# A change to a kernel

A Trainium2 kernel in raw Bass. Each change is traced through the code before it is run; then its result is given, and at the end why.

## The inputs

The reference program's inputs, by name, type and shape:

~~~text
x: float32 [64, 32, 256]
ctx_1024: float32 [64, 257, 256]
mask_Bx1xSxS2_bf0: bool [64, 1, 32, 257]
L0_xattn_q_w: float32 [256, 256]
L0_xattn_q_b: float32 [256]
L0_xattn_k_w: float32 [256, 256]
L0_xattn_k_b: float32 [256]
L0_xattn_v_w: float32 [256, 256]
L0_xattn_v_b: float32 [256]
L0_xattn_o_w: float32 [256, 256]
L0_xattn_o_b: float32 [256]
L0_attn_Wq: float32 [256, 256]
L0_attn_bq: float32 [256]
L0_attn_Wk: float32 [256, 256]
L0_attn_bk: float32 [256]
L0_attn_Wv: float32 [256, 256]
L0_attn_bv: float32 [256]
L0_attn_Wo: float32 [256, 256]
L0_attn_bo: float32 [256]
L0_ffn_weight: float8_e4m3fn [256, 256]
L0_ffn_weight_scale: float32 []
L0_ffn_bias: float32 [256]
L1_xattn_w_q: float32 [256, 256]
L1_xattn_b_q: float32 [256]
L1_xattn_w_k: float32 [256, 256]
L1_xattn_b_k: float32 [256]
L1_xattn_w_v: float32 [256, 256]
L1_xattn_b_v: float32 [256]
L1_xattn_w_o: float32 [256, 256]
L1_xattn_b_o: float32 [256]
L1_attn_gate_w1: float32 [256, 64]
L1_attn_gate_b1: float32 [64]
L1_attn_gate_w2: float32 [64, 32]
L1_attn_gate_b2: float32 [32]
L1_attn_U_w: float32 [256, 32]
L1_attn_V_w: float32 [256, 32]
L1_attn_conv_w: float32 [256, 3]
L1_attn_out_w: float32 [32, 256]
L1_attn_out_b: float32 [256]
L1_ffn_router_w: float32 [256, 8]
L1_ffn_router_b: float32 [8]
L1_ffn_sw1: float32 [256, 512]
L1_ffn_sb1: float32 [512]
L1_ffn_sw2: float32 [512, 256]
L1_ffn_sb2: float32 [256]
L1_ffn_rw1: float32 [8, 256, 512]
L1_ffn_rb1: float32 [8, 512]
L1_ffn_rw2: float32 [8, 512, 256]
L1_ffn_rb2: float32 [8, 256]
~~~

## The kernel

This version passes the check below. Parts that the changes do not touch are left out, as marked.

~~~python
from contextlib import ExitStack
import numpy as np
import concourse.bass as bass
from concourse import mybir
F32 = mybir.dt.float32
F32R = mybir.dt.float32r
BF16 = mybir.dt.bfloat16
I32 = mybir.dt.int32
U8 = mybir.dt.uint8
FP8 = mybir.dt.float8e4
ALU = mybir.AluOpType
ACT = mybir.ActivationFunctionType
AX = mybir.AxisListType
B, S, D = 64, 32, 256
SK = 257
SP = SK + SK % 2
P = 128
NT = B * S // P
BT = P // S
H, DH = 16, 16
G = H // BT
L = BT
LAST = 32 + 2 * G
KC = D // P
U = 4
R, GH = 32, 64
E, HID = 8, 512
EX = E + 1
HM = HID // P
TG = 4
EPS = 1e-5
MASKED = -1e30
CAUSAL = -1e9
def build(nc, a):
    with ExitStack() as ctx:
        def sb(name, shape, dt=F32):
            return ctx.enter_context(nc.sbuf_tensor(name, shape, dt))
        def sem(name):
            return ctx.enter_context(nc.semaphore(name))
        class Scratch(ExitStack):
            def __call__(self, name, shape, dt=F32):
                return self.enter_context(nc.sbuf_tensor(name, shape, dt))
        psum = ctx.enter_context(nc.psum_tensor("psum", [P, 8, 512], F32))
# ... lines 44 to 57 left out
        chain = sem("chain")
        chained = [0]
        passed = {}
        def hold(eng, semaphore, count):
            if eng not in passed:
                passed[eng] = sem(f"passed_{len(passed)}")
            eng.wait_ge(semaphore, count)
            eng.sem_inc(passed[eng], 1)
        def link(dve, ins, n=1):
            ins.then_inc(chain, 1)
            chained[0] += 1
            dve.wait_ge(chain, chained[0])
        layers = ["xattn0", "attn0", "ffn0", "xattn1", "mix1", "moe1"]
        var_ready, sqrt_ready, rstd_ready = sem("var_ready"), sem("sqrt_ready"), sem("rstd_ready")
        def dve_variance(dve):
            mean, var, tmp = ln_mv[:, :, 0], ln_mv[:, :, 1], ln_tmp[:, 0, :]
            link(dve, nc.vector.tensor_tensor(tmp, bn_out[:, :, 1], bn_out[:, :, 4], ALU.subtract))
            link(dve, nc.vector.tensor_tensor(mean, bn_out[:, :, 1], bn_out[:, :, 4], ALU.add))
            link(dve, nc.vector.tensor_scalar(mean, mean, 0.5, None, ALU.mult))
            link(dve, nc.vector.scalar_tensor_tensor(out=tmp, in0=tmp, scalar=0.25, in1=tmp, op0=ALU.mult, op1=ALU.mult))
            link(dve, nc.vector.tensor_tensor(var, bn_out[:, :, 2], bn_out[:, :, 5], ALU.add))
            nc.vector.scalar_tensor_tensor(out=var, in0=var, scalar=1.0 / D, in1=tmp, op0=ALU.mult,
                                           op1=ALU.add).then_inc(var_ready, 1)
        def act_sqrt(act, n):
            nc.scalar.preload_act_table(ACT.Sqrt)
            act.wait_ge(var_ready, layers.index(n) + 1)
            nc.scalar.activation(ln_tmp[:, 0, :], ln_mv[:, :, 1], ACT.Sqrt, bias=eps[:, 0:1]).then_inc(sqrt_ready, 1)
        def dve_rstd(dve, n):
            dve.wait_ge(sqrt_ready, layers.index(n) + 1)
            r, s = ln_rstd[:, :], ln_tmp[:, 1, :]
            link(dve, nc.vector.reciprocal(r, ln_tmp[:, 0, :]))
            link(dve, nc.vector.scalar_tensor_tensor(out=s, in0=ln_mv[:, :, 1], scalar=eps[:, 0:1], in1=r,
                                                     op0=ALU.add, op1=ALU.mult))
            link(dve, nc.vector.tensor_tensor(s, s, r, ALU.mult))
            link(dve, nc.vector.tensor_scalar(s, s, -0.5, 1.5, ALU.mult, ALU.add))
            ins = nc.vector.tensor_tensor(r, r, s, ALU.mult)
            ins.then_inc(rstd_ready, 1)
            dve.wait_ge(rstd_ready, layers.index(n) + 1)
        def dve_normalise(t, out):
            return nc.vector.tensor_scalar(out, x[:, t, :], ln_mv[:, t, 0:1], ln_rstd[:, bass.ds(t, 1)],
                                           ALU.subtract, ALU.mult)
        class Small:
            def __init__(self, name, cross):
                self.name, self.cross = name, cross
# ... lines 102 to 121 left out
        def bank(u, k):
            return psum[:, 2 * u + k, :]
        def steps(eng, step):
            for s in range(U):
                step(lambda d: (s - d, (s - d) % U), lambda d: s - d >= 0)
            with eng.Fori(1, NT // U) as i:
                for u in range(U):
                    step(lambda d: (U * i + u - d, (u - d) % U), lambda d: True)
            for s in range(NT, NT + U):
                step(lambda d: (s - d, (s - d) % U), lambda d: s - d < NT)
        def small_tensor(pe, c):
# ... lines 133 to 139 left out
            def scores(u, r):
                nc.tensor.matmul(bank(u, r)[:, 0:D], ident_b[:], causal_b[:].unsqueeze(1).broadcast_to([P, D // S, S]),
                                 start=True, stop=False, skip_group_check=True)
                for k in range(KC):
                    for b in range(BT):
                        j = k * BT + b
                        mm = nc.tensor.matmul(bank(u, r)[:, j * S:(j + 1) * S], sm_qbd[64 * r:64 * r + 64, u, k, b, :],
                                              sm_kT[64 * r:64 * r + 64, u, k, b * S:(b + 1) * S],
                                              start=False, stop=(j == KC * BT - 1), skip_group_check=True)
                return mm
            def step(n, live):
# ... lines 151 to 166 left out
                if live(1):
                    t, u = n(1)
                    pe.wait_ge(sm["xT_ready"], first + t + 1)
                    if not (isinstance(t, int) and t < U):
                        pe.wait_ge(sm["x_updated"], first + t - U + 1)
                    if c.cross:
# ... lines 173 to 260 left out
        def spread_heads(copy, src, dst):
            for r in range(2):
                for rb in range(2):
                    v = src[64 * rb:64 * rb + 64, 0:D].rearrange("p (bb j r q) -> p r bb j q", bb=BT // 2, j=L // 2, r=2)[:, r]
                    w = dst[64 * r:64 * r + 64].rearrange("p j (bb rb) q -> p rb bb j q", rb=2)[:, rb]
                    ins = copy(w, v)
            return ins
        def small_vector(dve, c):
# ... lines 269 to 273 left out
            def step(n, live):
# ... lines 275 to 289 left out
                if live(1):
# ... lines 291 to 297 left out
                    sn3 = sm_sind[:].rearrange("p s (h d) -> p (s h) d", d=DH)
                    wide = [P, 2 * H, DH]
                    half = [P, 2 * H, DH // 2]
                    nc.vector.tensor_tensor(cs3, qk3, rope_cos[:].unsqueeze(1).broadcast_to(wide), ALU.mult).then_inc(sm["rope_parts"], 1)
                    nc.vector.tensor_tensor(sn3[:, :, 0:8], qk3[:, :, 8:16],
                                            rope_sin[:, 0:8].unsqueeze(1).broadcast_to(half), ALU.mult).then_inc(sm["rope_parts"], 1)
# ... lines 304 to 333 left out
        def spread_queries(eng, dst, src):
            return eng.tensor_tensor(
                dst.rearrange("p b (l q) -> p b l q", l=L),
                src.rearrange("p (b q) -> p b q", b=BT).unsqueeze(2).broadcast_to([P, BT, L, S]),
                head_scale[:].unsqueeze(1).unsqueeze(3).broadcast_to([P, BT, L, S]), ALU.mult)
        def pick_heads(src, rinv, dst):
            for l in range(L):
                q = slice(S * l, S * l + S)
                v = src[q].rearrange("p k (j l d) -> p l (k j) d", l=L, d=DH)[:, l]
                r = rinv[q].unsqueeze(2).broadcast_to([S, rinv.shape[1], DH])
                o = dst[q]
                if len(o.shape) == 4:
                    v, r = (z.rearrange("p (g b) d -> p g b d", g=G) for z in (v, r))
                ins = nc.vector.tensor_tensor(o, v, r, ALU.mult)
            return ins
        def row_stats(dve, t, updated, count, stats):
            hold(dve, updated, count)
            nc.vector.bn_stats(bn_out[:, t, :], x[:, t, :]).then_inc(stats, 1)
        def pool_bias(pool, norm_ready, x_biased, bias_ready, b_o, before=0):
            pool.wait_ge(bias_ready, 1)
            with pool.Fori(0, NT) as t:
                pool.wait_ge(norm_ready, before + t + 1)
                nc.gpsimd.tensor_tensor(x[:, t, :], x[:, t, :], b_o, ALU.add).then_inc(x_biased, 1)
# ... lines 357 to 364 left out
        ROUNDS = NT // U
        def ffn_weights(dve):
            dve.wait_ge(f8["weights_loaded"], 16 * 3)
            link(dve, nc.vector.tensor_copy(f8_int[:], f8_bits[:]))
            link(dve, nc.vector.tensor_scalar(f8_mag[:], f8_int[:], 127, None, ALU.bitwise_and))
            link(dve, nc.vector.tensor_scalar(f8_high[:], f8_mag[:], 120.0, None, ALU.is_ge))
            link(dve, nc.vector.scalar_tensor_tensor(out=f8_byte[:], in0=f8_high[:], scalar=-8.0, in1=f8_int[:],
                                                     op0=ALU.mult, op1=ALU.add))
            nc.vector.scalar_tensor_tensor(out=f8_w[:].rearrange("p k n -> p (k n)"), in0=f8_high[:], scalar=1.0,
                                           in1=f8_byte[:].bitcast(FP8), op0=ALU.add, op1=ALU.mult).then_inc(f8["w_ready"], 1)
# ... lines 375 to 378 left out
            def scales(i):
                for u in range(U):
                    dve.wait_ge(f8["norm_ready"], U * i + u + 1)
                    nc.vector.tensor_reduce(f8_amax[:, u:u + 1], f8_xn[:, i % 2, u, :], AX.X, ALU.max,
                                            apply_absolute_value=True).then_inc(f8["amax_ready"], 1)
                dve.wait_ge(f8["amax_ready"], U * (i + 1))
                nc.vector.tensor_scalar(f8_scale[:], f8_amax[:], 1e-12, 1.0 / 448.0, ALU.max, ALU.mult).then_inc(f8["scale_ready"], 1)
                dve.wait_ge(f8["scale_ready"], i + 1)
                nc.vector.reciprocal(f8_inv[:], f8_scale[:]).then_inc(f8["inv_ready"], 1)
                nc.vector.tensor_scalar(f8_total[:, i % 2, :], f8_scale[:], f8_ws[:, 0:1], None, ALU.mult).then_inc(f8["total_ready"], 1)
            def outputs(i):
                dve.wait_ge(f8["total_ready"], i + 1)
                for u in range(U):
                    t = U * i + u
                    dve.wait_ge(f8["out_done"], t + 1)
                    dve.wait_ge(f8["x_biased"], t + 1)
                    nc.vector.scalar_tensor_tensor(out=x[:, t, :], in0=bank(u, 1)[:, 0:D], scalar=f8_total[:, i % 2, u:u + 1],
                                                   in1=x[:, t, :], op0=ALU.mult, op1=ALU.add).then_inc(f8["x_updated"], 1)
                for u in range(U):
                    row_stats(dve, U * i + u, f8["x_updated"], U * i + u + 1, f8["stats_ready"])
# ... lines 399 to 419 left out
        def ffn_pool(pool):
            pool.wait_ge(f8["w_ready"], 1)
            for i in range(ROUNDS):
                for u in range(U):
                    t = U * i + u
                    pool.wait_ge(f8["norm_ready"], t + 1)
                    nc.gpsimd.tensor_tensor(x[:, t, :], x[:, t, :], f8_bias[:], ALU.add).then_inc(f8["x_biased"], 1)
                for u in range(U):
                    pool.wait_ge(f8["magic_ready"], U * i + u + 1)
                    v = f8_xn[:, i % 2, u, :]
                    nc.gpsimd.tensor_tensor(v, v, f8_magic[:, u, :], ALU.add).then_inc(f8["added"], 1)
# ... lines 431 to 447 left out
            def normalise(i):
                for u in range(U):
                    t = U * i + u
                    nc.scalar.activation(f8_xn[:, i % 2, u, :], x[:, t, :], ACT.Identity, bias=f8_shift[:, t:t + 1],
                                         scale=ln_rstd[:, t:t + 1]).then_inc(f8["norm_ready"], 1)
            def scale(i):
                act.wait_ge(f8["inv_ready"], i + 1)
                for u in range(U):
                    v = f8_xn[:, i % 2, u, :]
                    nc.scalar.activation(v, v, ACT.Identity, scale=f8_inv[:, u:u + 1]).then_inc(f8["scaled"], 1)
# ... lines 458 to 487 left out
        J = BT * G
# ... lines 489 to 523 left out
        def context_high(act, t, par, k):
            act.wait_ge(x1["ctx_loaded"], 16 * (t + 1))
            nc.scalar.activation(x1_cs[par][0][:, k, :], x1_ctx[:, k, :], ACT.Copy).then_inc(x1["ctx_high"], 1)
        def mask(act, t, par):
            act.wait_ge(x1["mask_loaded"], 16 * (t + 1))
            nc.scalar.activation(x1_mask[par][:, :, 0:SK], x1_mask8[:], ACT.Copy).then_inc(x1["mask_ready"], 1)
        def queries_high(act, t):
            nc.scalar.activation(x1_qhigh[:].rearrange("p h g c -> p g h c"),
                                 x1_qT[:, :, bass.ds(t * P, P)].rearrange("p g (h c) -> p g h c", h=2),
                                 ACT.Copy).then_inc(x1["q_high"], 1)
# ... lines 534 to 554 left out
        ORDER = [(0, "k0", 1, 0), (1, "k1", 1, 0), (2, "plT", 1, -1), (3, "v", 1, 0),
# ... lines 556 to 558 left out
        PIECES = len(ORDER)
        LEAD = 13
        HJ = J // 2
        STACK = 2 * 32 + HJ
        def kv_bank(n):
            return psum[:, n % 2, :]
        def place(kind, b=0):
            return next(n for n, (_, k, bb, _) in enumerate(ORDER) if (k, bb) == (kind, b))
        def kv_count(n, t):
            return PIECES // 2 * (t + 1) + n // 2 - (LEAD // 2 - n % 2)
        def kv_free(eng, n, t):
            eng.wait_ge(x1[f"kv{n % 2}_free"], kv_count(n, t))
        def kv_done(eng, n, t):
            eng.wait_ge(x1[f"kv{n % 2}_done"], kv_count(n, t))
        def kv_taken(eng, n, t):
            eng.wait_ge(x1[f"kv{n % 2}_free"], kv_count(n, t) + 1)
        def x1_tiles(eng, tile):
            tile(0, 0, False, True, True)
            with eng.Fori(0, (NT - 2) // 2) as i:
                for n in range(2):
                    tile(2 * i + (1 + n), (1 + n) % 2, True, True, True)
            tile(NT - 1, (NT - 1) % 2, True, True, False)
            tile(NT, NT % 2, True, False, False)
        def exact(out, pairs, first, last, **kw):
            for n, (v, w) in enumerate(pairs):
                mm = nc.tensor.matmul(out, v, w, start=(first and n == 0), stop=(last and n == len(pairs) - 1), **kw)
            return mm
        def parts(v, w):
            return ((v[0], w[0]), (v[0], w[1]), (v[1], w[0]))
        def x1_piece(pe, n, t, par):
            _, kind, b, whose = ORDER[n]
            ct = x1_cs[(par + 1) % 2 if whose == 1 else par]
            out = kv_bank(n)
            if kind == "k0" and b == 0:
                pe.wait_ge(x1["ctx_split"], t + 1 + 1)
            kv_free(pe, n, t)
# ... lines 595 to 598 left out
            elif kind in ("k0", "k1"):
                m = slice(int(kind[1]) * P, int(kind[1]) * P + P)
                for k in range(KC):
                    mm = exact(out[:, 0:SP], parts([w[:, k, m] for w in x1_wks], [c[:, k, b * SP:(b + 1) * SP] for c in ct]),
# ... lines 603 to 621 left out
        def x1_no_piece(pe, n, t):
            kv_free(pe, n, t)
            pe.sem_inc(x1[f"kv{n % 2}_done"], 1)
            pe.sem_inc(x1[f"kv{n % 2}_free"], 1)
        def x1_tensor(pe):
# ... lines 627 to 635 left out
            def last_key(t, h):
                kv_taken(pe, place("plT", h), t)
                nc.tensor.matmul(psum[:, 6 + h, :], x1_plT[:], x1_vlbd[:, h, :, :].rearrange("p j d -> p (j d)"),
                                 start=False, stop=True, skip_group_check=True).then_inc(x1["last_done"], 1)
            def tile(t, par, before, own, after):
                there = {-1: before, 0: own, 1: after}
                for s in range(J):
# ... lines 643 to 666 left out
                    if before if s < 3 else own:
# ... lines 668 to 672 left out
                        for c in range(2):
                            mm = nc.tensor.matmul(psum[:, 6 + b // 2, (b % 2) * D + g * 64:(b % 2) * D + (g + 1) * 64],
                                                  x1_pT[:, j % 2, c, :], x1_v[:, b % 2, c, g * 64:(g + 1) * 64],
                                                  start=(b % 2 == 0 and g == 0 and c == 0), stop=False, skip_group_check=True)
                        mm.then_inc(x1["pv_done"], 1)
                    for n, (at, _, _, whose) in enumerate(ORDER):
                        if at == s:
                            if there[whose]:
                                x1_piece(pe, n, t, par)
                            else:
                                x1_no_piece(pe, n, t)
                    if s == 4 and before:
                        last_key(t, 1)
                    if s == 12 and own:
                        pe.wait_ge(x1["vlbd_ready"], t + 1)
                        last_key(t, 0)
            x1_tiles(pe, tile)
        def x1_scalar(act):
            nc.scalar.preload_act_table(ACT.Exp)
            def take(n, t):
                _, kind, b, _ = ORDER[n]
                if kind in ("k0", "k1"):
                    m = int(kind[1])
                    hold(act, x1[f"kv{n % 2}_done"], kv_count(n, t))
                    for r in range(2):
# ... lines 698 to 705 left out
                elif kind == "vl":
                    if not (isinstance(t, int) and t < 0):
                        act.wait_ge(x1["vlbd_ready"], t + 1)
                    kv_done(act, n, t)
# ... lines 710 to 722 left out
            def tile(t, par, before, own, after):
                there = {-1: before, 0: own, 1: after}
                for s in range(J):
# ... lines 726 to 739 left out
                    for n, (at, _, _, whose) in enumerate(ORDER):
                        if at == s and there[whose]:
                            take(n, t)
            x1_tiles(act, tile)
        def x1_vector(dve):
            dve.wait_ge(x1["x_biased"], NT)
            def take(n, t):
                _, kind, b, whose = ORDER[n]
                freed = x1[f"kv{n % 2}_free"]
                if kind in ("k0", "k1"):
                    m = int(kind[1])
                    dve.wait_ge(x1["k_high"], 2 * BT * (t + whose) + 2 * b + m + 1)
                    for r in range(2):
# ... lines 753 to 776 left out
            def inverse(h, n):
                c = slice(h * HJ, (h + 1) * HJ)
                nc.vector.tensor_scalar(x1_void[:, c], x1_nmax[:, c], 1e10, 0.0, ALU.mult, ALU.mult)
                nc.vector.reciprocal(x1_rinv[:, c], x1_sum[:, c]).then_inc(x1["rinv_ready"], 1)
                dve.wait_ge(x1["rinv_ready"], 2 * n + 1)
                nc.vector.tensor_tensor(x1_rinv[:, c], x1_rinv[:, c], x1_void[:, c], ALU.add).then_inc(x1["rinv_ready"], 1)
            def heads(h, n):
                dve.wait_ge(x1["rinv_ready"], 2 * n + 2)
                dve.wait_ge(x1["last_done"], n + 1)
                c = slice(h * HJ, (h + 1) * HJ)
                pick_heads(psum[:, 6 + h:7 + h, :], x1_rinv[:, c], x1_o[:, c, :]).then_inc(x1["heads_ready"], 1)
            for n in range(LEAD, PIECES):
                if ORDER[n][3] == 1 and ORDER[n][1] != "vl":
                    take(n, -1)
            def tile(t, par, before, own, after):
                there = {-1: before, 0: own, 1: after}
                for s in range(J):
# ... lines 794 to 803 left out
                    for n, (at, _, _, whose) in enumerate(ORDER):
                        if at == s - 1 and there[whose]:
                            take(n, t)
                    if s == 0 and own:
                        take(place("vl"), t - 1)
                    if s == 3 and before:
                        dve.wait_ge(x1["exp_ready"], J * t)
                        inverse(1, 2 * t - 1)
                    if s == 4 and before:
                        heads(1, 2 * t - 1)
                    if s == 11 and own:
                        dve.wait_ge(x1["exp_ready"], J * t + HJ)
                        inverse(0, 2 * t)
                    if s == 12 and own:
                        heads(0, 2 * t)
                    if s == 15 and before:
                        n = place("out")
                        hold(dve, x1[f"kv{n % 2}_free"], kv_count(n, t) + 1)
# ... lines 822 to 825 left out
        def x1_pool_weights(pool):
            pool.wait_ge(x1["weights_loaded"], 16 * 8)
            pool.wait_ge(var_ready, layers.index("xattn1") + 1)
            for v in x1_mask:
                nc.gpsimd.memset(v[:], 0.0).then_inc(x1["zeroed"], 1)
            for v in (x1_plT, x1_vls):
                nc.gpsimd.memset(v[:].bitcast(F32), 0.0).then_inc(x1["zeroed"], 1)
            for w, (high, low) in ((x1_wk, x1_wks), (x1_wv, x1_wvs)):
                nc.gpsimd.tensor_copy(high[:], w[:]).then_inc(x1["w_split"], 1)
                pool.wait_ge(x1["w_split"], 1 if w is x1_wk else 3)
                nc.gpsimd.tensor_tensor(low[:], w[:], high[:].bitcast(F32), ALU.subtract).then_inc(x1["w_split"], 1)
        def x1_context(pool, t, par):
            high, low = x1_cs[par]
            pool.wait_ge(x1["ctx_high"], KC * (t + 1))
            nc.gpsimd.tensor_tensor(low[:], x1_ctx[:], high[:].bitcast(F32), ALU.subtract).then_inc(x1["ctx_split"], 1)
        def x1_pool(pool):
            def queries(t):
                own = x1_qT[:, :, bass.ds(t * P, P)].rearrange("p g (h c) -> p g h c", h=2)
                hold(pool, x1["q_high"], t + 1)
                nc.gpsimd.tensor_tensor(x1_qlow[:].rearrange("p h g c -> p g h c"), own, x1_qhigh[:].rearrange("p h g c -> p g h c").bitcast(F32),
                                        ALU.subtract).then_inc(x1["q_low"], 1)
            def spread(t, h):
                if h == 0:
                    pool.wait_ge(x1["q_low"], t + 1)
                for dst, src in ((x1_qh, x1_qhigh), (x1_ql, x1_qlow)):
                    shape = [P, 2 * G, L, S]
                    ins = nc.gpsimd.tensor_tensor(
                        dst[:, h].rearrange("p g b (l q) -> p (g b) l q", l=L),
                        src[:, h].rearrange("p g (b q) -> p (g b) q", b=2).unsqueeze(2).broadcast_to(shape),
                        head_scale[:].unsqueeze(1).unsqueeze(3).broadcast_to(shape), ALU.mult)
                ins.then_inc(x1["qbd_ready"], 1)
# ... lines 857 to 890 left out
        mx = {s: sem(f"mix1_{s}") for s in (
            "weights_loaded", "taps_ready", "bias_ready", "norm_ready", "xT_done", "xT_ready", "huv_done", "h_ready",
            "gate_done", "gate_ready", "sum_ready", "gu_ready", "glob_ready", "out_done", "x_biased", "x_updated", "stats_ready")}
        def turned(u):
            return psum[:, 5 + 2 * (u // 2), (u % 2) * D:(u % 2 + 1) * D]
        def mix_vector(dve):
# ... lines 897 to 905 left out
            def normalise(i):
                if i > 0:
                    dve.wait_ge(mx["xT_done"], U * i)
                for u in range(U):
                    dve_normalise(U * i + u, sm_xn[:, u, :]).then_inc(mx["norm_ready"], 1)
            normalise(0)
            for i in range(ROUNDS):
# ... lines 913 to 917 left out
                nc.vector.tensor_tensor_scan(mx_sum[on_u, :], mx_keep[on_v, :], psum[on_v, 1, :], 0.0, ALU.mult,
                                             ALU.add).then_inc(mx["sum_ready"], 1)
                dve.wait_ge(mx["gate_ready"], i + 1)
                nc.vector.tensor_tensor(mx_gu[on_u, :], psum[on_u, 1, :], mx_gate[on_u, :], ALU.mult).then_inc(mx["gu_ready"], 1)
                dve.wait_ge(mx["gu_ready"], i + 1)
# ... lines 923 to 931 left out
        def mix_tensor(pe):
            pe.wait_ge(mx["weights_loaded"], 16 * 8)
            def turn(i):
                for u in range(U):
                    pe.wait_ge(mx["norm_ready"], U * i + u + 1)
                    for k in range(KC):
                        mm = nc.tensor.transpose(turned(u)[:, k * P:(k + 1) * P], sm_xn[:, u, k * P:(k + 1) * P], ident[:])
                    mm.then_inc(mx["xT_done"], 1)
            turn(0)
            pe.wait_ge(mx["taps_ready"], 3 * KC + 4)
            for i in range(ROUNDS):
                xT = mx_xT[i % 2]
                pe.wait_ge(mx["xT_ready"], U * (i + 1))
                for k in range(KC):
                    mm = nc.tensor.matmul(psum[:, 1, :], mx_w[:, k, :], xT[:, 1, k, 1:1 + U * P], start=(k == 0), stop=(k == KC - 1))
                mm.then_inc(mx["huv_done"], 1)
                for u in range(U):
                    if i > 0:
                        pe.wait_ge(mx["x_updated"], U * (i - 1) + u + 1)
                    for k in range(KC):
                        for j in range(3):
                            nc.tensor.matmul(bank(u, 0)[:, k * P:(k + 1) * P], xT[:, j, k, u * P + j:(u + 1) * P + j],
                                             mx_taps[:, k, j, :], start=(k == 0 and j == 0), stop=False, skip_group_check=True)
                    if u == 0:
                        pe.wait_ge(mx["h_ready"], i + 1)
                        nc.tensor.matmul(psum[on_u, 3, :], mx_w2[:], mx_h[:], start=True, stop=True).then_inc(mx["gate_done"], 1)
                        if i + 1 < ROUNDS:
                            turn(i + 1)
                pe.wait_ge(mx["glob_ready"], i + 1)
                for u in range(U):
                    nc.tensor.matmul(bank(u, 0)[:, 0:D], mx_glob[on_u, u * P:(u + 1) * P], mx_wo[on_u, :], start=False, stop=True,
                                     skip_group_check=True).then_inc(mx["out_done"], 1)
        def mix_scalar(act):
            act_sqrt(act, "mix1")
            nc.scalar.preload_act_table(ACT.Sigmoid)
            act.wait_ge(mx["taps_ready"], 3 * KC + 4)
            def take(i):
                for u in range(U):
                    act.wait_ge(mx["xT_done"], U * i + (u // 2 + 1) * 2)
                    for j, (s0, s1) in enumerate(((0, S - 1), (0, S), (1, S))):
                        src = turned(u).rearrange("p (k b s) -> p k b s", k=KC, b=BT)
                        dst = mx_xT[i % 2][:, j, :, 1 + u * P:1 + (u + 1) * P].rearrange("p k (b s) -> p k b s", b=BT)
                        ins = nc.scalar.activation(dst[:, :, :, s0:s1], src[:, :, :, s0:s1], ACT.Copy)
                    ins.then_inc(mx["xT_ready"], 1)
            take(0)
            for i in range(ROUNDS):
                act.wait_ge(mx["huv_done"], i + 1)
                nc.scalar.activation(mx_h[:], psum[0:GH, 1, :], ACT.Relu, bias=mx_b1[:, 0:1]).then_inc(mx["h_ready"], 1)
                act.wait_ge(mx["gate_done"], i + 1)
                nc.scalar.activation(mx_gate[on_u, :], psum[on_u, 3, :], ACT.Sigmoid, bias=mx_b2[on_u, 0:1]).then_inc(mx["gate_ready"], 1)
                if i + 1 < ROUNDS:
                    take(i + 1)
        me_raw = sb("me_raw", [P, 2, 1024])
        me_b1 = sb("me_b1", [P, EX, HM])
        me_b2 = sb("me_b2", [EX, D])
        me_rw = sb("me_rw", [P, KC, E])
        me_rb = sb("me_rb", [P, E])
        me_before = sb("me_before", [P, E, E])
        me = {s: sem(f"moe1_{s}") for s in (
            "weights_loaded", "router_split", "norm_ready", "xT_done", "xh_ready", "xl_ready", "lT_done", "lT_ready", "logits_done", "logits_read",
            "exp_ready", "gate_ready", "gT_done", "gT_ready", "raw_loaded", "w1h", "w1_split", "w2_split",
            "up_done", "h_ready", "hh_ready", "hl_ready", "down_done", "acc_ready", "stored")}
        def split(dve, high, low, src, sem_h, count, sem_l):
            nc.vector.tensor_copy(high, src).then_inc(sem_h, 1)
            dve.wait_ge(sem_h, count)
            nc.vector.tensor_tensor(low, src, high.bitcast(F32), ALU.subtract).then_inc(sem_l, 1)
        def moe_weights(dve, e, par):
            dve.wait_ge(me["raw_loaded"], 16 * (e + 1))
            split(dve, me_wh[par][:, 0, :], me_wl[par][:, 0, :], me_raw[:, 0, :], me["w1h"], 2 * e + 1, me["w1_split"])
            split(dve, me_wh[par][:, 1, :], me_wl[par][:, 1, :], me_raw[:, 1, :], me["w1h"], 2 * e + 2, me["w2_split"])
        def moe_prep_vector(dve):
            dve.wait_ge(me["weights_loaded"], 16 * 5)
            link(dve, nc.vector.tensor_copy(me_rwh[:], me_rw[:]))
            link(dve, nc.vector.tensor_tensor(me_rwl[:], me_rw[:], me_rwh[:].bitcast(F32), ALU.subtract))
            nc.vector.memset(me_gate[:], 1.0).then_inc(me["router_split"], 1)
            dve_rstd(dve, "moe1")
            with dve.Fori(0, NT // U) as i:
                for u in range(U):
                    dve_normalise(U * i + u, sm_xn[:, u, :]).then_inc(me["norm_ready"], 1)
                for u in range(U):
                    t = U * i + u
                    dve.wait_ge(me["xh_ready"], t + 1)
                    nc.vector.tensor_tensor(me_xl[:, :, bass.ds(t * P, P)], bank(u, 0)[:, 0:D].rearrange("p (k s) -> p k s", k=KC),
                                            me_xh[:, :, bass.ds(t * P, P)].bitcast(F32), ALU.subtract).then_inc(me["xl_ready"], 1)
        def moe_gates(dve):
            dve.wait_ge(me["logits_done"], 1)
            dve.wait_ge(me["router_split"], 1)
            wide = [P, NT, E]
            link(dve, nc.vector.tensor_tensor(me_pr[:], logits(), me_rb[:].unsqueeze(1).broadcast_to(wide), ALU.add))
            link(dve, nc.vector.tensor_reduce(me_st[:], me_pr[:], AX.X, ALU.max))
            nc.vector.tensor_tensor(me_pr[:], me_pr[:], me_st[:].unsqueeze(2).broadcast_to(wide), ALU.subtract).then_inc(me["logits_read"], 1)
            dve.wait_ge(me["exp_ready"], 1)
            link(dve, nc.vector.tensor_reduce(me_st[:], me_pr[:], AX.X, ALU.add))
            link(dve, nc.vector.reciprocal(me_st[:], me_st[:]))
            link(dve, nc.vector.tensor_tensor(me_pr[:], me_pr[:], me_st[:].unsqueeze(2).broadcast_to(wide), ALU.mult))
            full = [P, NT, E, E]
            mine, other = me_pr[:].unsqueeze(3).broadcast_to(full), me_pr[:].unsqueeze(2).broadcast_to(full)
            link(dve, nc.vector.tensor_tensor(me_cmp[:], other, mine, ALU.is_equal))
            link(dve, nc.vector.tensor_tensor(me_cmp[:], me_cmp[:], me_before[:].unsqueeze(1).broadcast_to(full), ALU.mult))
            link(dve, nc.vector.tensor_tensor(me_cmp2[:], other, mine, ALU.is_gt))
            link(dve, nc.vector.tensor_tensor(me_cmp[:], me_cmp[:], me_cmp2[:], ALU.add))
            link(dve, nc.vector.tensor_reduce(me_rank[:], me_cmp[:], AX.X, ALU.add))
            link(dve, nc.vector.tensor_scalar(me_rank[:], me_rank[:], 2.0, None, ALU.is_lt))
            nc.vector.tensor_tensor(me_gate[:, :, 0:E], me_rank[:], me_pr[:], ALU.mult).then_inc(me["gate_ready"], 1)
        def logits():
            return bank(3, 1)[:, 0:NT * E].rearrange("p (t e) -> p t e", t=NT)
        def moe_prep_tensor(pe):
            pe.wait_ge(me["router_split"], 1)
            with pe.Fori(0, NT // U) as i:
                for u in range(U):
                    pe.wait_ge(me["norm_ready"], U * i + u + 1)
                    for k in range(KC):
                        mm = nc.tensor.transpose(bank(u, 0)[:, k * P:(k + 1) * P], sm_xn[:, u, k * P:(k + 1) * P], ident[:])
                    mm.then_inc(me["xT_done"], 1)
                pe.wait_ge(me["xl_ready"], U * (i + 1))
                pe.wait_ge(me["lT_ready"], 1 + i)
                for k in range(KC):
                    rows = [v[:, k, bass.ds(i * (U * P), U * P)] for v in (me_xh, me_xl)]
                    mm = exact(bank(1, 1)[0:E, :], parts([w[:, k, :] for w in (me_rwh, me_rwl)], rows), k == 0, k == KC - 1)
                mm.then_inc(me["lT_done"], 1)
            pe.wait_ge(me["lT_ready"], 1 + NT // U)
            for t in range(NT):
                mm = nc.tensor.transpose(bank(3, 1)[:, t * E:(t + 1) * E], me_lT[:, t * P:(t + 1) * P], ident[0:E, 0:E])
            mm.then_inc(me["logits_done"], 1)
        def moe_prep_scalar(act):
            act_sqrt(act, "moe1")
            act.wait_ge(me["raw_loaded"], 16)
            for m in range(2):
                nc.scalar.activation(me_wh[0][:, m, :], me_raw[:, m, :], ACT.Copy).then_inc(me["w1h"], 1)
            with act.Fori(0, NT // U) as i:
                for u in range(U):
                    t = U * i + u
                    hold(act, me["xT_done"], t + 1)
                    nc.scalar.activation(me_xh[:, :, bass.ds(t * P, P)], bank(u, 0)[:, 0:D].rearrange("p (k s) -> p k s", k=KC),
                                         ACT.Copy).then_inc(me["xh_ready"], 1)
                hold(act, me["lT_done"], i + 1)
                nc.scalar.activation(me_lT[:, bass.ds(i * (U * P), U * P)], bank(1, 1)[0:E, :], ACT.Copy).then_inc(me["lT_ready"], 1)
            act.wait_ge(me["logits_read"], 1)
            nc.scalar.activation(me_pr[:], me_pr[:], ACT.Exp).then_inc(me["exp_ready"], 1)
        NG = NT // TG
        def down_psum(gr, tau):
            return psum[:, 4 + 2 * (gr % 2) + tau // 2, (tau % 2) * D:(tau % 2) * D + D]
        def moe_experts(eng, expert):
            expert(0, 0)
            gates_turned(eng)
            with eng.Fori(0, (EX - 3) // 2) as i:
                for n in range(2):
                    expert(2 * i + (1 + n), (1 + n) % 2)
            expert(EX - 2, (EX - 2) % 2)
            expert(EX - 1, (EX - 1) % 2)
        def gates_turned(eng):
            for i in range(NT // U):
                if eng is nc.tensor:
                    if i == 0:
                        eng.wait_ge(me["h_ready"], HM * NG)
                        eng.wait_ge(me["gate_ready"], 1)
                    for u in range(U):
                        mm = nc.tensor.transpose(psum[0:EX, i, u * P:(u + 1) * P], me_gate[:, U * i + u, :], ident[:])
                    mm.then_inc(me["gT_done"], 1)
                elif eng is nc.scalar:
                    eng.wait_ge(me["gT_done"], i + 1)
                    nc.scalar.copy(me_gT[:, i * U * P:(i + 1) * U * P], psum[0:EX, i, :]).then_inc(me["gT_ready"], 1)
        def moe_tensor(pe):
            pairs = lambda vh, vl, wh, wl: ((vh, wh), (vh, wl), (vl, wh))
            def expert(e, par):
                wh, wl = me_wh[par], me_wl[par]
                last = isinstance(e, int) and e == EX - 1
                if not isinstance(e, int):
                    pe.wait_ge(me["gT_ready"], NT // U)
                pe.wait_ge(me["w1_split"], e + 1)
                for gr in range(NG):
                    done = NG * e + gr
                    toks = slice(gr * 512, (gr + 1) * 512)
                    for m in range(HM):
                        n = 0
                        for k in range(KC):
                            cols = slice(k * 512 + m * P, k * 512 + (m + 1) * P)
                            for w, v in pairs(wh[:, 0, cols], wl[:, 0, cols], me_xh[:, k, toks], me_xl[:, k, toks]):
                                mm = nc.tensor.matmul(psum[:, m, :], w, v, start=(n == 0), stop=(n == 5))
                                n += 1
                        mm.then_inc(me["up_done"], 1)
                    if gr == 0:
                        pe.wait_ge(me["w2_split"], 1 + e + 1)
                    if not isinstance(e, int) or done >= 2:
                        pe.wait_ge(me["acc_ready"], TG * (done - 1))
                    for m in range(HM):
                        pe.wait_ge(me["hl_ready"], HM * done + m + 1)
                        w2 = slice(m * D, (m + 1) * D)
                        for tau in range(TG):
                            rows = slice(tau * P, (tau + 1) * P)
                            if last and m == 0:
                                t = TG * gr + tau
                                nc.tensor.matmul(down_psum(gr, tau), me_gT[:, t * P:(t + 1) * P], me_b2[:], start=(tau % 2 == 0),
                                                 stop=False, skip_group_check=True)
                            for n, (v, w) in enumerate(pairs(me_hh[:, m, rows], me_hl[:, m, rows], wh[:, 1, w2], wl[:, 1, w2])):
                                mm = nc.tensor.matmul(down_psum(gr, tau), v, w, start=(not last and m == 0 and n == 0 and tau % 2 == 0),
                                                      stop=(m == HM - 1 and n == 2), skip_group_check=True)
                    mm.then_inc(me["down_done"], 1)
            moe_experts(pe, expert)
        def moe_scalar(act):
            nc.scalar.preload_act_table(ACT.Gelu)
            def expert(e, par):
                for gr in range(NG):
                    for m in range(HM):
                        n = HM * (NG * e + gr) + m + 1
                        hold(act, me["up_done"], 1 + n)
                        bias = me_b1[:, e, m:m + 1] if isinstance(e, int) else me_b1[:, bass.ds(e, 1), m:m + 1].rearrange("p e m -> p (e m)")
                        nc.scalar.activation(me_h[:, m, :], psum[:, m, :], ACT.Gelu, bias=bias).then_inc(me["h_ready"], 1)
            moe_experts(act, expert)
        def moe_vector(dve):
            def expert(e, par):
                for gr in range(NG):
                    for m in range(HM):
                        n = HM * (NG * e + gr) + m + 1
                        dve.wait_ge(me["h_ready"], n)
                        split(dve, me_hh[:, m, :], me_hl[:, m, :], me_h[:, m, :], me["hh_ready"], n, me["hl_ready"])
                    dve.wait_ge(me["down_done"], 1 + NG * e + gr + 1)
                    for tau in range(TG):
                        t = TG * gr + tau
                        nc.vector.scalar_tensor_tensor(out=x[:, t, :], in0=down_psum(gr, tau), scalar=me_gate[:, t, bass.ds(e, 1)],
                                                       in1=x[:, t, :], op0=ALU.mult, op1=ALU.add).then_inc(me["acc_ready"], 1)
                    if gr == 1 and not (isinstance(e, int) and e == EX - 1):
                        moe_weights(dve, e + 1, 1 - par)
            moe_gates(dve)
            moe_experts(dve, expert)
        with Scratch() as scratch:
            for c in smalls:
                c.w_qkv = scratch(f"{c.name}_w_qkv", [P, KC, 3 * D])
                c.w_o = scratch(f"{c.name}_w_o", [P, KC, D])
                c.b_qk = scratch(f"{c.name}_b_qk", [P, 2 * D])
                c.b_v = scratch(f"{c.name}_b_v", [P, KC, P])
                c.b_o = scratch(f"{c.name}_b_o", [P, D])
            sm_xT = scratch("sm_xT", [P, U, KC, P])
            sm_cT = scratch("sm_cT", [P, U, KC, P])
            sm_qk = scratch("sm_qk", [P, U, 2, D])
            sm_cosd = scratch("sm_cosd", [P, 2, D])
            sm_sind = scratch("sm_sind", [P, 2, D])
            sm_vbd = scratch("sm_vbd", [P, U, G, BT, 64])
            sm_qbd = scratch("sm_qbd", [P, U, KC, BT, P])
            sm_kT = scratch("sm_kT", [P, U, KC, P])
            sm_p = scratch("sm_p", [P, U, BT * G, S])
            sm_max = scratch("sm_max", [P, U, BT * G])
            sm_sum = scratch("sm_sum", [P, U, BT * G])
            sm_rinv = scratch("sm_rinv", [P, U, BT * G])
            sm_pT = scratch("sm_pT", [P, U, G, P])
            sm_o = scratch("sm_o", [P, U, BT * G, DH])
            sm_oT = scratch("sm_oT", [P, U, KC, BT, S])
            f8_xn = scratch("f8_xn", [P, 2, U, D])
            f8_magic = scratch("f8_magic", [P, U, D])
            f8_q = scratch("f8_q", [P, U, D], BF16)
            f8_qT = scratch("f8_qT", [P, U, KC, P], BF16)
            f8_amax = scratch("f8_amax", [P, U])
            f8_scale = scratch("f8_scale", [P, U])
            f8_inv = scratch("f8_inv", [P, U])
            f8_total = scratch("f8_total", [P, 2, U])
            f8_shift = scratch("f8_shift", [P, NT])
            f8_int = scratch("f8_int", [P, KC * D], I32)
            f8_mag = scratch("f8_mag", [P, KC * D], I32)
            f8_high = scratch("f8_high", [P, KC * D])
            f8_byte = scratch("f8_byte", [P, KC * D], U8)
        with Scratch() as scratch:
            x1_xT = scratch("x1_xT", [P, KC, U * P])
            x1_qT = scratch("x1_qT", [P, G, NT * P])
            x1_mask = [scratch(f"x1_mask{n}", [S, BT, SP], BF16) for n in range(2)]
            x1_wks = [scratch(f"x1_wk{n}", [P, KC, D], F32R) for n in ("h", "l")]
            x1_wvs = [scratch(f"x1_wv{n}", [P, KC, D], F32R) for n in ("h", "l")]
            x1_cs = [[scratch(f"x1_ctx{par}{n}", [P, KC, BT * SP + LAST], F32R) for n in ("h", "l")] for par in range(2)]
            x1_qhigh = scratch("x1_qhigh", [P, 2, G, 2 * S], F32R)
            x1_qlow = scratch("x1_qlow", [P, 2, G, 2 * S], F32R)
            x1_qh = scratch("x1_qh", [P, 2, G, 2, P], F32R)
            x1_ql = scratch("x1_ql", [P, 2, G, 2, P], F32R)
            x1_k = scratch("x1_k", [P, 2, G, SP], F32R)
            x1_v = scratch("x1_v", [P, 2, 2, D])
            x1_vls = scratch("x1_vls", [STACK, 2 * D], F32R)
            x1_vlbd = scratch("x1_vlbd", [STACK, 2, HJ, 64], F32R)
            x1_p = scratch("x1_p", [P, BT * G, SK])
            x1_nmax = scratch("x1_nmax", [P, BT * G])
            x1_sum = scratch("x1_sum", [P, BT * G])
            x1_rinv = scratch("x1_rinv", [P, BT * G])
            x1_void = scratch("x1_void", [P, BT * G])
            x1_pT = scratch("x1_pT", [P, 2, 2, P])
            x1_plT = scratch("x1_plT", [STACK, P], F32R)
            x1_o = scratch("x1_o", [P, BT * G, DH])
            x1_oT = scratch("x1_oT", [P, KC, BT, S])
        with Scratch() as scratch:
            mx_taps = scratch("mx_taps", [P, KC, 3, P])
            mx_xT = [scratch(f"mx_xT{n}", [P, 3, KC, U * P + 2]) for n in range(2)]
            mx_h = scratch("mx_h", [GH, U * P])
            mx_gate = scratch("mx_gate", [GH + R, U * P])
            mx_sum = scratch("mx_sum", [GH + R, U * P])
            mx_gu = scratch("mx_gu", [GH + R, U * P])
            mx_glob = scratch("mx_glob", [GH + R, U * P])
        with Scratch() as scratch:
            me_xh = scratch("me_xh", [P, KC, NT * P], F32R)
            me_xl = scratch("me_xl", [P, KC, NT * P], F32R)
            me_wh = [scratch(f"me_wh{n}", [P, 2, 1024], F32R) for n in range(2)]
            me_wl = [scratch(f"me_wl{n}", [P, 2, 1024], F32R) for n in range(2)]
            me_h = scratch("me_h", [P, HM, 512])
            me_hh = scratch("me_hh", [P, HM, 512], F32R)
            me_hl = scratch("me_hl", [P, HM, 512], F32R)
            me_rwh = scratch("me_rwh", [P, KC, E], F32R)
            me_rwl = scratch("me_rwl", [P, KC, E], F32R)
            me_lT = scratch("me_lT", [E, NT * P])
            me_pr = scratch("me_pr", [P, NT, E])
            me_st = scratch("me_st", [P, NT])
            me_cmp = scratch("me_cmp", [P, NT, E, E])
            me_cmp2 = scratch("me_cmp2", [P, NT, E, E])
# ... lines 1239 to 1243 left out
        def _(sp):
# ... lines 1245 to 1278 left out
            with sp.Fori(0, EX) as e:
                hold(sp, me["w2_split"], 1 + e)
                sp.dma_start(me_raw[:], a["moe1_w"][e]).then_inc(me["raw_loaded"], 16)
            for gr in range(NG):
                sp.wait_ge(me["acc_ready"], TG * (NG * (EX - 1) + gr + 1))
                sp.dma_start(out_tiles[:, TG * gr:TG * (gr + 1), :], x[:, TG * gr:TG * (gr + 1), :]).then_inc(me["stored"], 16)
            sp.wait_ge(me["stored"], 16 * NG)
        @block.tensor
# ... lines 1287 to 1300 left out
        def _(act):
            act.wait_ge(consts_loaded, 16 * 8)
            small_scalar(act, small["xattn0"])
            small_scalar(act, small["attn0"])
            ffn_scalar(act)
            x1q_scalar(act)
            x1_scalar(act)
            mix_scalar(act)
            moe_prep_scalar(act)
            moe_scalar(act)
# ... lines 1311 to 1355 left out
def layout(inputs):
    f = {k: np.asarray(v) for k, v in inputs.items()}
    out = {}
    rows = lambda w: np.ascontiguousarray(w.reshape(KC, P, -1).transpose(1, 0, 2))
    wide = lambda v: np.ascontiguousarray(np.broadcast_to(v.reshape(1, -1), (P, v.size)))
    heads = lambda w, order=range(G): np.ascontiguousarray(
        w.reshape(G, 2, 2, DH, -1)[list(order)].transpose(2, 0, 3, 1, 4).reshape(P, KC, -1))
# ... lines 1363 to 1373 left out
    for name, q, k, v, o, perm in (
# ... lines 1375 to 1383 left out
        out[f"{name}_w_o"] = heads(w[3], parity)
        out[f"{name}_b_qk"] = wide(np.concatenate([b[0][perm], b[1][perm]]))
        out[f"{name}_b_v"] = np.ascontiguousarray(np.broadcast_to(heads(b[2], parity), (P, KC, P)))
        out[f"{name}_b_o"] = wide(b[3])
    out["ffn0_w"] = rows(f["L0_ffn_weight"].view(np.uint8).T).reshape(P, KC * D)
    out["ffn0_ws"] = np.ascontiguousarray(np.broadcast_to(f["L0_ffn_weight_scale"].reshape(1, 1), (P, 1)))
    out["ffn0_bias"] = wide(f["L0_ffn_bias"])
    for n in "qkv":
        out[f"xattn1_w{n}"] = rows(f[f"L1_xattn_w_{n}"].T)
# ... lines 1393 to 1395 left out
    out["xattn1_bv"] = np.ascontiguousarray(np.broadcast_to(heads(f["L1_xattn_b_v"]), (P, KC, P)))
    out["xattn1_bo"] = wide(f["L1_xattn_b_o"])
    out["mix1_w"] = rows(np.concatenate([f["L1_attn_gate_w1"], f["L1_attn_U_w"], f["L1_attn_V_w"]], axis=1))
    out["mix1_b1"] = f["L1_attn_gate_b1"].reshape(GH, 1)
# ... lines 1400 to 1402 left out
    out["mix1_wo"] = f["L1_attn_out_w"]
    out["mix1_bo"] = wide(f["L1_attn_out_b"])
    w1 = np.concatenate([f["L1_ffn_rw1"], f["L1_ffn_sw1"][None]])
    w2 = np.concatenate([f["L1_ffn_rw2"], f["L1_ffn_sw2"][None]])
# ... lines 1407 to 1412 left out
    out["moe1_rw"] = rows(f["L1_ffn_router_w"])
    out["moe1_rb"] = wide(f["L1_ffn_router_b"])
    p = np.arange(P)
    out["ident"] = np.eye(P, dtype=np.float32)
# ... lines 1417 to 1432 left out
def kernel(**inputs):
    import concourse.bacc as bacc
    from concourse.bass_utils import run_bass_kernel_spmd
    arrays = layout(inputs)
    nc = bacc.Bacc("TRN2", target_bir_lowering=False, num_devices=1)
    args = {}
    for name, v in arrays.items():
        args[name] = nc.dram_tensor(f"in_{name}", v.shape, mybir.dt.from_np(v.dtype), kind="ExternalInput").ap()
    args["out"] = nc.dram_tensor("out_x", (B * S, D), F32, kind="ExternalOutput").ap()
    build(nc, args)
    r = run_bass_kernel_spmd(nc, [{f"in_{k}": v for k, v in arrays.items()}], core_ids=[0])
    return r.results[0]["out_x"].reshape(B, S, D)
~~~

## The check

Each version is built for the chip and then run in the instruction-level simulator with its race detector on. The run must end, and the outputs must be finite and agree with the reference within bounds. A version can fail by a data race, a semaphore race, a deadlock, NaN or inf, wrong values, a read of memory that it has not written, or a refusal by the build. The simulator fills memory that was never written with NaN and refuses most reads of bytes that still belong to an earlier tile.

## Change 1, to the kernel above

~~~diff
--- before.py
+++ after.py
@@ -1020,6 +1020,8 @@
             link(dve, nc.vector.tensor_tensor(me_pr[:], logits(), me_rb[:].unsqueeze(1).broadcast_to(wide), ALU.add))
             link(dve, nc.vector.tensor_reduce(me_st[:], me_pr[:], AX.X, ALU.max))
             nc.vector.tensor_tensor(me_pr[:], me_pr[:], me_st[:].unsqueeze(2).broadcast_to(wide), ALU.subtract).then_inc(me["logits_read"], 1)
+        def moe_gates_end(dve):
+            wide = [P, NT, E]
             dve.wait_ge(me["exp_ready"], 1)
             link(dve, nc.vector.tensor_reduce(me_st[:], me_pr[:], AX.X, ALU.add))
             link(dve, nc.vector.reciprocal(me_st[:], me_st[:]))
@@ -1145,6 +1147,8 @@
                         n = HM * (NG * e + gr) + m + 1
                         dve.wait_ge(me["h_ready"], n)
                         split(dve, me_hh[:, m, :], me_hl[:, m, :], me_h[:, m, :], me["hh_ready"], n, me["hl_ready"])
+                    if isinstance(e, int) and (e, gr) == (0, 0):
+                        moe_gates_end(dve)
                     dve.wait_ge(me["down_done"], 1 + NG * e + gr + 1)
                     for tau in range(TG):
                         t = TG * gr + tau
~~~

### Trace

1. The hunks in order.
Hunk 1 cuts `moe_gates` after the subtract that increments `logits_read`. The rest becomes `moe_gates_end(dve)`, with its own `wide = [P, NT, E]`; it touches `me_pr`, `me_st`, `me_before`, `me_cmp`, `me_cmp2`, `me_rank`, `me_gate`, `chain`, `exp_ready` and `gate_ready`.
Hunk 2 calls `moe_gates_end(dve)` inside `moe_vector`'s `expert`, for `(e, gr) == (0, 0)`, after the four `split` calls and before `dve.wait_ge(me["down_done"], 1 + NG * e + gr + 1)`.

2. Is the moved half emitted exactly once, with every name bound? `moe_experts` calls `expert(0, 0)` with Python integers and `gr` comes from `range(NG)`. The condition holds once, outside the `Fori`; the loop's `e` is not an int. `wide` is redefined, and `full`, `mine` and `other` are defined inside the moved half. The first half uses only its own `wide`. No name is missing.

3. Do the `chain` counts still match? `link` adds 1 to `chained[0]` at emission and waits for that value on VectorE. The two links of the first half precede the links of the second half on the same queue, and the `split` calls between them use `hh_ready` and `hl_ready`. Emission order equals queue order, so every wait meets its own increment.

4. Can the new order deadlock? ScalarE finishes `moe_prep_scalar` with `act.wait_ge(me["logits_read"], 1)`, then Exp into `me_pr`, then `moe_scalar`. `logits_read` is still incremented before `expert(0, 0)` on VectorE. TensorE waits for `gate_ready` only in `gates_turned`, after its whole expert 0. For gr = 0 it waits for `hl_ready` up to 4, which VectorE's splits give before the gates. For done = 2, `pe.wait_ge(me["acc_ready"], TG * (done - 1))` needs 4, from VectorE's gr = 0 sums, which follow the gates. No cycle is closed.

5. Does PSUM stay safe? Logits live in bank 7 (`bank(3, 1)`). The linked add reads them in the first half, before any split. `down_psum(1, tau)` reaches banks 6 and 7 only after `hl_ready` of gr = 1. The logits are gone by then.

6. Are the moved reads of `me_pr` and `me_st` ordered? ScalarE's Exp waits for `logits_read`, which the subtract increments on completion, and VectorE waits for `exp_ready` before the sum. That covers both the new `me_pr` and the overwriting of `me_st`. The inner steps up to `me_rank` are each linked. These accesses hold.

7. What orders the last write of the moved half, `nc.vector.tensor_tensor(me_gate[:, :, 0:E], me_rank[:], me_pr[:], ALU.mult).then_inc(me["gate_ready"], 1)`, before its first reader on VectorE? It is not a `link`, and no printed VectorE line waits for `gate_ready`.
Before the change, the next VectorE instructions were the `split` calls: each copies, increments `hh_ready` and executes `dve.wait_ge(sem_h, count)`. VectorE is strict FIFO, so seeing the completion of such a later copy covered the gate write. Only afterwards did the sums read `me_gate`.

8. The same question for the new order, with numbers. At e = 0, gr = 0 the queue holds: splits for n = 1..4 with waits `hh_ready` 1..4; the gate chain; the unlinked `me_gate` write; a wait for `down_done` >= 2; then `scalar_tensor_tensor` for tau = 0 with `scalar=me_gate[:, t, bass.ds(e, 1)]`, t = 0, column 0. Column 0 lies in `0:E`. The next engine instruction on VectorE after the write reads the bytes just written, as a per-partition scalar.

9. Does `down_done` close it? TensorE's increment for gr = 0 follows waits on `w1_split`, `w2_split` and `hl_ready` 1..4. The last of these is incremented by the fourth split's subtract, issued before the gate chain. `gate_ready` is waited for only after expert 0. So `down_done` can reach 2 while the gate write is in flight or not even issued; it carries nothing about that write. The unseen increment behind the constant 1 cannot stand for this write.

10. Does queue order suffice on VectorE? The Trainium skill's VectorE page says the drain between instructions does not make a same-engine read after write safe, and that a [P,1] result used as the next instruction's scalar operand was measured stale without a semaphore. This pair has that shape. The kernel's `link` on every dependent pair fits that rule.

11. For other trips, e = 0 with gr = 1 runs splits and their waits first, so later `me_gate` reads are covered. TensorE's transposes wait for `gate_ready`. Only the gr = 0 sums are exposed.

12. Weighing: names, counts, PSUM and progress hold. The remaining fault is the unordered VectorE write and read of `me_gate`, present on every schedule. A race detector should report it at the first sum of expert 0, before any stale value could reach the output check. The forecast is a data race.

Verdict before the run: it fails with a data race (chance of passing: 5 in 100).

### Result

The version failed with a data race.

~~~text
RaceCondition: Single-core race (core 0)
READ(me_gate) without proper synchronization with prior op WRITE(me_gate) which is DVE instruction #2077, but this READ is only synchronized with DVE instructions through #2076.
Prior Instruction I-8759 : DVE TensorTensor wait:S[chain]>=71 out=[dt.float32@me_gate_set:[[144, 128], [9, 16], [1, 8]]] in=[dt.float32@me_rank_set:[[128, 128], [1, 128]], dt.float32@me_pr_set:[[128, 128], [1, 128]]] op=AluOpType.mult  update:S[moe1_gate_ready]++1
Current Instruction I-8761 : DVE TensorScalarPtr wait:S[moe1_down_done]>=2 out=[dt.float32@x_set:[[4096, 128], [1, 256]]] in=[dt.float32@psum_set+2048:[[4096, 128], [1, 256]], dt.float32@me_gate_set:[[144, 128], [1, 1]], dt.float32@x_set:[[4096, 128], [1, 256]]] op0=AluOpType.mult reverse0=False op1=AluOpType.add reverse1=False apply_transpose=False is_tensor_scalar_addr=False is_scalar_tensor_tensor=True is_tensor_tensor_scan=False negate_second_output=False  update:S[moe1_acc_ready]++1
Prior Instruction Traceback:
  File
~~~

## Trying a fix

Steps 7 to 10 found it: DVE instruction #2077, I-8759, writes `me_gate` and increments `gate_ready`; I-8761 reads it, synchronized only through #2076, after waiting for `down_done` >= 2. VectorE must wait for `gate_ready` before its first sum.

~~~diff
--- before.py
+++ after.py
@@ -1036,4 +1036,5 @@
             link(dve, nc.vector.tensor_scalar(me_rank[:], me_rank[:], 2.0, None, ALU.is_lt))
             nc.vector.tensor_tensor(me_gate[:, :, 0:E], me_rank[:], me_pr[:], ALU.mult).then_inc(me["gate_ready"], 1)
+            dve.wait_ge(me["gate_ready"], 1)
         def logits():
             return bank(3, 1)[:, 0:NT * E].rearrange("p (t e) -> p t e", t=NT)
~~~

The added wait meets the one increment of `gate_ready`, made by the write just ahead of it, so it cannot block and the first sum sees the finished gates. TensorE's own wait for 1 stays valid because the count is unchanged. The gates still follow the first four splits. A second hidden fault remains possible, but progress, PSUM and the `me_pr` accesses trace cleanly. Chance of passing: 94 in 100.

The patched version passed the check.

The run confirms that the added wait orders the write of `me_gate` before the first sum and that the moved half ends with right values; the patched version was not run on a chip. The patch cures the fault and gives up no part of the change. The cause's "must wait for `gate_ready`" is too narrow: any VectorE wait that covers the write, or an explicit drain, would do.

## Why change 1 failed

The rule is the one that the message applies and the Trainium skill's VectorE page supports: a same-engine read after a write needs a wait that covers the write, or an explicit drain, because the drain that follows each VectorE instruction by itself does not make the pair safe. Before the change, the `dve.wait_ge(sem_h, count)` waits of the splits, on copies issued after the gate write, covered it. The read takes a per-partition scalar, as in the case measured stale there, but the write is a product over `[P, NT, E]` and not a `[P, 1]` statistic, and a wait for `down_done` stands between the two. Nothing there makes the pair safe on a chip, but no measurement named there is of this very pair.

The trace in hindsight. Steps 7 to 9 decided it. Steps 7 and 8 hold. Step 10 overstates `link`, since `split` orders its own dependent pair by `sem_h`. It also goes too far with "This pair has that shape": only the scalar read matches the measured case, while the write is of `me_gate[:, :, 0:E]`, not of a [P,1] result. Where the increment behind the constant 1 in step 9 comes from cannot be checked in the printed code; the message shows only that the wait for `down_done` did not cover the write. The patched version's run bears out steps 2 to 6 in the simulator: the moved half runs to the end with right values, no race and no deadlock. Whether a chip would have read a stale value was not run.

To carry over. When a VectorE block that ends in an unlinked write is moved past instructions whose waits followed it, look for a remaining wait that covers that last write before the next VectorE read of the same bytes.
